# Slot-major layout for the transposed feature buffer XT, with full 128-row Gram matmuls

A Trainium2 kernel in raw Bass, reviewed for correctness before it was run.

## The reference

~~~python
import numpy as np
import jax
import jax.numpy as jnp
def _softmax(x, axis=-1):
    return jax.nn.softmax(x, axis=axis)
def _gelu(x):
    return jax.nn.gelu(x, approximate=True)
def _silu(x):
    return jax.nn.silu(x)
def _sigmoid(x):
    return jax.nn.sigmoid(x)
def _layernorm(x, axis=-1, eps=1e-05):
    m = jnp.mean(x, axis=axis, keepdims=True)
    v = jnp.var(x, axis=axis, keepdims=True)
    return (x - m) / jnp.sqrt(v + eps)
def _scatter_add(tgt, idx, src, axis=0):
    return tgt.at[idx].add(src)
def _segment_sum(src, seg, n):
    return jax.ops.segment_sum(src, seg, n)
kernel_name = 'mk_dlrm_tower_d1_rec_r8_4ba464'
def setup_inputs(seed: int=0):
    np.random.seed(seed)
    _w = jnp.asarray
    def _rec_inputs():
        import jax
        import jax.numpy as jnp
        _tk = jax.random.key(seed)
        ids = jnp.stack([jax.random.randint(jax.random.fold_in(_tk, 200 + f), (512,), 0, v, jnp.int32) for f, v in enumerate([125000, 1000, 1250, 1250, 1250, 1000, 1250, 1000, 1250, 1000, 12500, 12500, 1000, 12500, 1250, 1250, 12500, 12500, 1000, 1250, 12500, 1250, 12500, 12500, 1000, 1000])], axis=1)
        tbl_0 = 0.05 * jax.random.normal(jax.random.fold_in(_tk, 500 + 0), (125000, 128), jnp.float32)
        tbl_1 = 0.05 * jax.random.normal(jax.random.fold_in(_tk, 500 + 1), (1000, 128), jnp.float32)
        tbl_2 = 0.05 * jax.random.normal(jax.random.fold_in(_tk, 500 + 2), (1250, 128), jnp.float32)
        tbl_3 = 0.05 * jax.random.normal(jax.random.fold_in(_tk, 500 + 3), (1250, 128), jnp.float32)
        tbl_4 = 0.05 * jax.random.normal(jax.random.fold_in(_tk, 500 + 4), (1250, 128), jnp.float32)
        tbl_5 = 0.05 * jax.random.normal(jax.random.fold_in(_tk, 500 + 5), (1000, 128), jnp.float32)
        tbl_6 = 0.05 * jax.random.normal(jax.random.fold_in(_tk, 500 + 6), (1250, 128), jnp.float32)
        tbl_7 = 0.05 * jax.random.normal(jax.random.fold_in(_tk, 500 + 7), (1000, 128), jnp.float32)
        tbl_8 = 0.05 * jax.random.normal(jax.random.fold_in(_tk, 500 + 8), (1250, 128), jnp.float32)
        tbl_9 = 0.05 * jax.random.normal(jax.random.fold_in(_tk, 500 + 9), (1000, 128), jnp.float32)
        tbl_10 = 0.05 * jax.random.normal(jax.random.fold_in(_tk, 500 + 10), (12500, 128), jnp.float32)
        tbl_11 = 0.05 * jax.random.normal(jax.random.fold_in(_tk, 500 + 11), (12500, 128), jnp.float32)
        tbl_12 = 0.05 * jax.random.normal(jax.random.fold_in(_tk, 500 + 12), (1000, 128), jnp.float32)
        tbl_13 = 0.05 * jax.random.normal(jax.random.fold_in(_tk, 500 + 13), (12500, 128), jnp.float32)
        tbl_14 = 0.05 * jax.random.normal(jax.random.fold_in(_tk, 500 + 14), (1250, 128), jnp.float32)
        tbl_15 = 0.05 * jax.random.normal(jax.random.fold_in(_tk, 500 + 15), (1250, 128), jnp.float32)
        tbl_16 = 0.05 * jax.random.normal(jax.random.fold_in(_tk, 500 + 16), (12500, 128), jnp.float32)
        tbl_17 = 0.05 * jax.random.normal(jax.random.fold_in(_tk, 500 + 17), (12500, 128), jnp.float32)
        tbl_18 = 0.05 * jax.random.normal(jax.random.fold_in(_tk, 500 + 18), (1000, 128), jnp.float32)
        tbl_19 = 0.05 * jax.random.normal(jax.random.fold_in(_tk, 500 + 19), (1250, 128), jnp.float32)
        tbl_20 = 0.05 * jax.random.normal(jax.random.fold_in(_tk, 500 + 20), (12500, 128), jnp.float32)
        tbl_21 = 0.05 * jax.random.normal(jax.random.fold_in(_tk, 500 + 21), (1250, 128), jnp.float32)
        tbl_22 = 0.05 * jax.random.normal(jax.random.fold_in(_tk, 500 + 22), (12500, 128), jnp.float32)
        tbl_23 = 0.05 * jax.random.normal(jax.random.fold_in(_tk, 500 + 23), (12500, 128), jnp.float32)
        tbl_24 = 0.05 * jax.random.normal(jax.random.fold_in(_tk, 500 + 24), (1000, 128), jnp.float32)
        tbl_25 = 0.05 * jax.random.normal(jax.random.fold_in(_tk, 500 + 25), (1000, 128), jnp.float32)
        _rk = jax.random.fold_in(_tk, 7)
        r_dense_x = -0.000514642 + 1.00011 * jax.random.normal(jax.random.fold_in(_rk, 101), (512, 128), jnp.float32)
        W_top1 = 0.0456912 * jax.random.normal(jax.random.fold_in(_tk, 801), (479, 512), jnp.float32)
        W_top2 = 0.0441942 * jax.random.normal(jax.random.fold_in(_tk, 802), (512, 256), jnp.float32)
        W_top3 = 0.0625 * jax.random.normal(jax.random.fold_in(_tk, 803), (256, 1), jnp.float32)
        b_top1 = jnp.zeros((512,), jnp.float32)
        b_top2 = jnp.zeros((256,), jnp.float32)
        return (r_dense_x, ids, tbl_0, tbl_1, tbl_2, tbl_3, tbl_4, tbl_5, tbl_6, tbl_7, tbl_8, tbl_9, tbl_10, tbl_11, tbl_12, tbl_13, tbl_14, tbl_15, tbl_16, tbl_17, tbl_18, tbl_19, tbl_20, tbl_21, tbl_22, tbl_23, tbl_24, tbl_25, W_top1, b_top1, W_top2, b_top2, W_top3)
    r_dense_x, ids, tbl_0, tbl_1, tbl_2, tbl_3, tbl_4, tbl_5, tbl_6, tbl_7, tbl_8, tbl_9, tbl_10, tbl_11, tbl_12, tbl_13, tbl_14, tbl_15, tbl_16, tbl_17, tbl_18, tbl_19, tbl_20, tbl_21, tbl_22, tbl_23, tbl_24, tbl_25, W_top1, b_top1, W_top2, b_top2, W_top3 = _rec_inputs()
    def _L0_rec_setup():
        import jax, jax.numpy as jnp
        import numpy as np
        F = 26
        D = 128
        B = 2048
        _TRIU_I, _TRIU_J = np.triu_indices(F + 1, k=1)
        _TRIU_I = jnp.asarray(_TRIU_I)
        _TRIU_J = jnp.asarray(_TRIU_J)
        key = jax.random.key(seed)
        k1, k2 = jax.random.split(key)
        sparse_x = jax.random.normal(k1, (B, F, D), dtype=jnp.float32)
        dense_x = jax.random.normal(k2, (B, D), dtype=jnp.float32)
        return {'sparse_x': sparse_x, 'dense_x': dense_x}
    _L0_rec_all = _L0_rec_setup()
    _L0_rec_in = {k: v for k, v in _L0_rec_all.items() if k in ()}
    del _L0_rec_all
    return {'r_dense_x': r_dense_x, 'ids': ids, 'tbl_0': tbl_0, 'tbl_1': tbl_1, 'tbl_2': tbl_2, 'tbl_3': tbl_3, 'tbl_4': tbl_4, 'tbl_5': tbl_5, 'tbl_6': tbl_6, 'tbl_7': tbl_7, 'tbl_8': tbl_8, 'tbl_9': tbl_9, 'tbl_10': tbl_10, 'tbl_11': tbl_11, 'tbl_12': tbl_12, 'tbl_13': tbl_13, 'tbl_14': tbl_14, 'tbl_15': tbl_15, 'tbl_16': tbl_16, 'tbl_17': tbl_17, 'tbl_18': tbl_18, 'tbl_19': tbl_19, 'tbl_20': tbl_20, 'tbl_21': tbl_21, 'tbl_22': tbl_22, 'tbl_23': tbl_23, 'tbl_24': tbl_24, 'tbl_25': tbl_25, 'W_top1': W_top1, 'b_top1': b_top1, 'W_top2': W_top2, 'b_top2': b_top2, 'W_top3': W_top3}
def reference(r_dense_x, ids, tbl_0, tbl_1, tbl_2, tbl_3, tbl_4, tbl_5, tbl_6, tbl_7, tbl_8, tbl_9, tbl_10, tbl_11, tbl_12, tbl_13, tbl_14, tbl_15, tbl_16, tbl_17, tbl_18, tbl_19, tbl_20, tbl_21, tbl_22, tbl_23, tbl_24, tbl_25, W_top1, b_top1, W_top2, b_top2, W_top3):
    import jax
    import jax.numpy as jnp
    def _L0_rec_ref(sparse_x, dense_x):
        import jax, jax.numpy as jnp
        import numpy as np
        F = 26
        D = 128
        B = 2048
        _TRIU_I, _TRIU_J = np.triu_indices(F + 1, k=1)
        _TRIU_I = jnp.asarray(_TRIU_I)
        _TRIU_J = jnp.asarray(_TRIU_J)
        combined = jnp.concatenate([sparse_x, dense_x[:, None, :]], axis=1)
        interact = jnp.einsum('bfd,bgd->bfg', combined, combined)
        return interact[:, _TRIU_I, _TRIU_J]
    e = jnp.stack([tbl_0[ids[:, 0]], tbl_1[ids[:, 1]], tbl_2[ids[:, 2]], tbl_3[ids[:, 3]], tbl_4[ids[:, 4]], tbl_5[ids[:, 5]], tbl_6[ids[:, 6]], tbl_7[ids[:, 7]], tbl_8[ids[:, 8]], tbl_9[ids[:, 9]], tbl_10[ids[:, 10]], tbl_11[ids[:, 11]], tbl_12[ids[:, 12]], tbl_13[ids[:, 13]], tbl_14[ids[:, 14]], tbl_15[ids[:, 15]], tbl_16[ids[:, 16]], tbl_17[ids[:, 17]], tbl_18[ids[:, 18]], tbl_19[ids[:, 19]], tbl_20[ids[:, 20]], tbl_21[ids[:, 21]], tbl_22[ids[:, 22]], tbl_23[ids[:, 23]], tbl_24[ids[:, 24]], tbl_25[ids[:, 25]]], axis=1)
    z = _L0_rec_ref(e, r_dense_x)
    z = z.reshape(z.shape[0], -1)
    h = jnp.concatenate([z, r_dense_x], axis=1)
    h = jnp.maximum(h @ W_top1 + b_top1, 0.0)
    h = jnp.maximum(h @ W_top2 + b_top2, 0.0)
    y = h @ W_top3
    return y
_drawn_inputs = setup_inputs
def setup_inputs(seed=0):
    import zlib
    import numpy as np
    out = dict(_drawn_inputs(seed))
    spreads = {'b_top1': (0.0, 0.1), 'b_top2': (0.0, 0.1)}
    factors = {}
    for name, (base, spread) in spreads.items():
        noise = np.random.default_rng([zlib.crc32(name.encode()), seed]).standard_normal(out[name].shape)
        drawn = base * np.exp(spread * noise) if base else spread * noise
        out[name] = jnp.asarray(drawn.astype(out[name].dtype))
    for name, factor in factors.items():
        out[name] = (out[name] * factor).astype(out[name].dtype)
    return out
~~~

## The kernel before

This version passed the check below.

~~~python
from contextlib import ExitStack
import concourse.bass as bass
from concourse import mybir
F32 = mybir.dt.float32
F16 = mybir.dt.float16
BF16 = mybir.dt.bfloat16
U32 = mybir.dt.uint32
I32 = mybir.dt.int32
I16 = mybir.dt.int16
ALU = mybir.AluOpType
ACT = mybir.ActivationFunctionType
P = 128
BATCH = 512
D = 128
TILES = BATCH // P
NTAB = 26
NVEC = NTAB + 1
SLOTS = 32
FIRST = 7
FEW = [(a, g) for g in range(FIRST) for a in range(g)]
QUAD = 4
NCOL = NVEC - FIRST
PART_COLS = NCOL // 4
BATCHES = 4
BSAMP = P // BATCHES
SPARE = SLOTS - NVEC
FEW_PER_CHUNK = 4 * SPARE
FEW_CHUNKS = -(-len(FEW) // FEW_PER_CHUNK)
FEW_COLS = (FEW_CHUNKS - 1) * P + SLOTS
FEW_PARTS = 3
FEW_GO = len(FEW) // FEW_PARTS
assert len(FEW) == FEW_PARTS * FEW_GO and FEW_CHUNKS == 2 and len(FEW) - FEW_PER_CHUNK <= SPARE
GRAM_ROWS = SLOTS * (QUAD - 1) + NVEC
H1, H2 = 512, 256
HC1, HC2 = H1 // P, H2 // P
BANK = 512
WARM_UP = 9
PER_TILE = 0
LATE = 3
BEFORE_L2 = [LATE + PER_TILE - 1] * (TILES - 2) + [1]
RING = 3
HOT = [1, 5, 7, 9, 12, 18]
HOT_ROWS = 1000
HOT_PARTS = 125
CHUNKS = HOT_ROWS // HOT_PARTS
PADDED_ROWS = P * CHUNKS
COLD = [f for f in range(NTAB) if f not in HOT]
GROUP_SIZES = [3, 4, 4, 4, 3, 2, 1]
SLOT_FIELD = [NTAB] + COLD + HOT
TURNED = 1 + len(COLD)
GROUPS = [list(range(sum(GROUP_SIZES[:g]), sum(GROUP_SIZES[:g + 1]))) for g in range(len(GROUP_SIZES))]
assert GROUPS[-1][-1] == TURNED - 1
NG = len(GROUPS)
FEW_AFTER = 2
def build(nc, x, ids, hot_ids_in, hot_tables, tables, w1_pairs, w1_dense, b1, w2, b2, w3, out):
    n_hot = len(HOT)
    assert all(t.shape[0] == PADDED_ROWS for t in hot_tables)
    with ExitStack() as ctx:
        def sb(name, shape, dt):
            return ctx.enter_context(nc.sbuf_tensor(name, shape, dt))
        def psum(name, shape, dt=F32):
            return ctx.enter_context(nc.psum_tensor(name, shape, dt))
        def sem(name):
            return ctx.enter_context(nc.semaphore(name))
        idx = sb("idx", [P, TILES, NTAB], U32)
        rows = sb("rows", [P, TILES, TURNED, D], F32)
        ident = sb("ident", [P, P], F32)
        XT = sb("XT", [P, BATCH, SLOTS], F32)
        denseT = sb("denseT", [P, BATCH], F32)
        few = sb("few", [P, TILES, FEW_COLS], F32)
        few_prod = sb("few_prod", [P, 2, D], F32)
        PAIRS = sb("PAIRS", [P, PART_COLS, BATCH], F32)
        W1P = sb("W1P", [P, PART_COLS, H1], F32)
        W1D = sb("W1D", [P, H1], F32)
        W2 = sb("W2", [P, HC1, H2], F32)
        W3 = sb("W3", [P, HC2], F32)
        B1 = sb("B1", [P, HC1], F32)
        B2 = sb("B2", [P, HC2], F32)
        h1 = sb("h1", [P, HC1, P], F32)
        h2 = sb("h2", [P, HC2, P], F32)
        y = sb("y", [1, BATCH], F32)
        hot_tab = [sb(f"hot_tab{i}", [P, CHUNKS * D], F32) for i in range(RING)]
        hot_rest = [sb(f"hot_rest{i}", [P, CHUNKS * D], F32) for i in range(2)]
        hot_low = [sb(f"hot_low{i}", [P, CHUNKS * D], BF16) for i in range(2)]
        hot_ids = sb("hot_ids", [P, n_hot, BATCH], I16)
        onehot = [sb(f"onehot{i}", [P, CHUNKS, BATCH], BF16) for i in range(2)]
        first_row_i = sb("first_row_i", [P, 1], I32)
        first_row = sb("first_row", [P, 1], F32)
        turn_ps = [psum(f"turn_ps{i}", [P, BANK]) for i in range(2)]
        gram_ps = psum("gram_ps", [P, 4, BANK])
        h1_ps = psum("h1_ps", [P, HC1, P])
        h2_ps = psum("h2_ps", [P, BANK])
        idx_in = sem("idx_in")
        dense_in = sem("dense_in")
        w1_in = sem("w1_in")
        w2_in = sem("w2_in")
        bias_in = sem("bias_in")
        hot_in = [sem(f"hot_in{i}") for i in range(RING)]
        ids_first_in = sem("ids_first_in")
        ids_rest_in = sem("ids_rest_in")
        gathered = [sem(f"gathered{g}") for g in range(NG)]
        ident_zero = sem("ident_zero")
        ident_ready = sem("ident_ready")
        iota_ready = sem("iota_ready")
        first_row_ready = sem("first_row_ready")
        padding_clear = sem("padding_clear")
        few_cleared = sem("few_cleared")
        rest_ready = sem("rest_ready")
        low_ready = sem("low_ready")
        onehot_ready = sem("onehot_ready")
        turned = sem("turned")
        turn_read = {"act": sem("turn_read_act"), "dve": sem("turn_read_dve")}
        gram_ready = sem("gram_ready")
        few_step = sem("few_step")
        pairs_zero = sem("pairs_zero")
        pairs_act = sem("pairs_act")
        pairs_dve = sem("pairs_dve")
        h1_sum = sem("h1_sum")
        h1_ready = sem("h1_ready")
        h2_sum = sem("h2_sum")
        h2_ready = sem("h2_ready")
        h1_ready_dve = sem("h1_ready_dve")
        h2_ready_dve = sem("h2_ready_dve")
        y_sum = sem("y_sum")
        y_ready = sem("y_ready")
        stored = sem("stored")
        block = ctx.enter_context(nc.Block())
        whole, by_tile = range(n_hot - PER_TILE), range(n_hot - PER_TILE, n_hot)
        fills, early = [], [("turn", 0, g) for g in range(NG)]
        for n in whole:
            fills.append(("hot", n, 0, TILES))
            if n:
                fills.append(early.pop(0))
        for n in by_tile:
            fills += [early.pop(0), ("hot", n, 0, 1)]
        fills += early
        n_first = len(fills)
        between = [[] for _ in range(TILES)]
        late = [[] for _ in range(TILES)]
        for t in range(TILES - 1):
            turns = [("turn", t + 1, g) for g in range(NG)]
            hots = [("hot", n, t + 1, t + 2) for n in by_tile]
            between[t] = hots[:1] + turns[:-LATE]
            late[t] = hots[1:] + turns[-LATE:]
        for t in range(TILES):
            fills += [("few", t)] + between[t] + late[t]
        fill_no = {item: i for i, item in enumerate(fills)}
        shared = between[0] + sum(late, [])
        reader = ["act" if i < n_first or item in shared[1::2] else "dve" for i, item in enumerate(fills)]
        few_bank = {t: turn_ps[fill_no[("few", t)] % 2] for t in range(TILES)}
        other_bank = turn_ps[1 - fill_no[("few", TILES - 1)] % 2]
        def fill_bank(i):
            early = [turn_ps[0][:], turn_ps[1][:], gram_ps[:, 0, :], gram_ps[:, 1, :]]
            return early[i % 4] if i < n_first else turn_ps[i % 2][:]
        def bank_before(i):
            if i < n_first:
                return i - 4
            return max([j for j in range(n_first) if j % 4 == i % 2], default=-1) if i - 2 < n_first else i - 2
        def wait_emptied(eng, upto):
            for who in ("act", "dve"):
                count = reader[:upto + 1].count(who)
                if count:
                    eng.wait_ge(turn_read[who], count)
        def fills_for_tile(t):
            return max(i for i, item in enumerate(fills)
                       if (item[2] <= t < item[3] if item[0] == "hot" else item[0] == "turn" and item[1] == t))
        def hot_done(n):
            return max(i for i, item in enumerate(fills) if item[:2] == ("hot", n)) + 1
        def gather_count(g):
            return sum(1 for s in GROUPS[g] if s > 0)
        @block.sync
        def _(sp):
            def load_hot(n):
                if n >= RING:
                    sp.wait_ge(turned, hot_done(n - RING))
                sp.dma_start(hot_tab[n % RING][:], hot_tables[n].rearrange("(p c) d -> p (c d)", c=CHUNKS)) \
                    .then_inc(hot_in[n % RING], 16)
            sp.dma_start(idx[:], ids.bitcast(U32).rearrange("(t p) f -> p t f", p=P)).then_inc(idx_in, 16)
            sp.dma_start(hot_ids[:, 0, :], hot_ids_in[:, 0, :]).then_inc(ids_first_in, 16)
            load_hot(0)
            sp.dma_start(hot_ids[:, 1:n_hot, :], hot_ids_in[:, 1:n_hot, :]).then_inc(ids_rest_in, 16)
            load_hot(1)
            sp.dma_start(rows[:, :, 0, :], x.rearrange("(t p) d -> p t d", p=P)).then_inc(dense_in, 16)
            for n in range(2, n_hot - 1):
                load_hot(n)
            sp.dma_start(W1P[:], w1_pairs).then_inc(w1_in, 16)
            sp.dma_start(W1D[:], w1_dense).then_inc(w1_in, 16)
            load_hot(n_hot - 1)
            sp.dma_start(B1[:], b1).then_inc(bias_in, 16)
            sp.dma_start(B2[:], b2).then_inc(bias_in, 16)
            sp.dma_start(W2[:], w2.rearrange("(c p) n -> p c n", p=P)).then_inc(w2_in, 16)
            sp.dma_start(W3[:], w3).then_inc(w2_in, 16)
            sp.wait_ge(y_ready, TILES)
            sp.dma_start(out.rearrange("b o -> o b"), y[:]).then_inc(stored, 16)
            sp.wait_ge(stored, 16)
        @block.gpsimd
        def _(pool):
            pool.wait_ge(ident_zero, 1)
            pool.affine_select(out=ident[:], in_=ident[:], compare_op=ALU.not_equal, fill=1.0, base=0,
                               pattern=[[-1, P]], channel_multiplier=1).then_inc(ident_ready, 1)
            pool.iota(first_row_i[:], pattern=[[1, 1]], base=0, channel_multiplier=-CHUNKS).then_inc(iota_ready, 1)
            nc.gpsimd.memset(few[:], 0.0).then_inc(few_cleared, 1)
            pool.wait_ge(idx_in, 16)
            for t in range(TILES):
                for g in range(NG):
                    if t:
                        pool.wait_ge(gathered[g], 16 * gather_count(g) * t)
                    for s in GROUPS[g]:
                        if s:
                            f = SLOT_FIELD[s]
                            pool.indirect_dma_start(
                                rows[:, t, s, :], None, tables[f],
                                bass.IndirectOffsetOnAxis(ap=idx[:, t, f:f + 1], axis=0)) \
                                .then_inc(gathered[g], 16)
        def empty_bank(eng, copy, i):
            eng.wait_ge(turned, i + 1)
            ps = fill_bank(i)
            item = fills[i]
            if item[0] == "hot":
                _, n, a, b = item
                copy(XT[:, a * P:b * P, TURNED + n], ps[:, 0:(b - a) * P]).then_inc(turn_read[reader[i]], 1)
                return
            _, t, g = item
            s0, n = GROUPS[g][0], len(GROUPS[g])
            here = slice(t * P, (t + 1) * P)
            if s0 == 0:
                copy(denseT[:, here], ps[:, 0:P])
            copy(XT[:, here, s0:s0 + n].rearrange("d s f -> d f s"),
                 ps[:, 0:n * P].rearrange("d (f s) -> d f s", f=n)).then_inc(turn_read[reader[i]], 1)
        def h1_out(t, n):
            if t == TILES - 1:
                return [h1_ps[:, 0, :], gram_ps[:, 0, 0:P], other_bank[:, 0:P], few_bank[t][:, 0:P]][n]
            return h1_ps[:, n, :]
        def h2_out(t, n):
            if t == TILES - 1 and n == 1:
                return gram_ps[:, 2, 0:P]
            return h2_ps[:, n * P:(n + 1) * P]
        def y_out(t):
            return gram_ps[0:1, 1, 0:P] if t == TILES - 1 else h2_ps[0:1, H2:H2 + P]
        def move_pairs(eng, copy, t, i, quads, done):
            eng.wait_ge(gram_ready, BATCHES * t + i + 1)
            banks = gram_ps[:, 2 * (i % 2):2 * (i % 2) + 2, 0:QUAD * QUAD * NCOL]
            b0 = t * P + i * BSAMP
            for j in quads:
                for s in range(4):
                    cols = slice(j * NCOL + s * PART_COLS, j * NCOL + (s + 1) * PART_COLS)
                    src = banks[32 * j:32 * j + NVEC].rearrange("a k (q n) -> a k q n", q=QUAD)[:, :, :, cols]
                    dst = PAIRS[32 * s:32 * s + NVEC, :, b0:b0 + BSAMP] \
                        .rearrange("a n (k q j) -> a k q j n", q=QUAD, j=QUAD)[:, :, :, j, :]
                    last = copy(dst, src)
            last.then_inc(done, 1)
        @block.scalar
        def _(act):
            def copy(dst, src):
                return nc.scalar.copy(dst, src)
            def relu1(t, n):
                nc.scalar.activation(h1[:, n, :], h1_out(t, n), ACT.Relu,
                                     bias=B1[:, n:n + 1]).then_inc(h1_ready, 1)
            def relu2(t, n):
                nc.scalar.activation(h2[:, n, :], h2_out(t, n), ACT.Relu,
                                     bias=B2[:, n:n + 1]).then_inc(h2_ready, 1)
            def keep_y(t):
                act.wait_ge(y_sum, t + 1)
                copy(y[0:1, t * P:(t + 1) * P], y_out(t)).then_inc(y_ready, 1)
            def zero_pairs(a, b):
                zeros = few[:, 0:1, 0:P].broadcast_to([P, b - a, P])
                for c in range(TILES):
                    cols = slice(c * P, (c + 1) * P)
                    last = nc.scalar.activation(PAIRS[:, a:b, cols], zeros, ACT.Identity)
                last.then_inc(pairs_zero, 1)
            act.wait_ge(few_cleared, 1)
            zero_pairs(0, PART_COLS // 2)
            zero_pairs(PART_COLS // 2, PART_COLS)
            for i in range(n_first):
                empty_bank(act, copy, i)
            for t in range(TILES):
                for i in range(BATCHES):
                    move_pairs(act, copy, t, i, (0, 1), pairs_act)
                    if 0 < t < TILES - 1 and i == 0:
                        keep_y(t - 1)
                if t == TILES - 1:
                    break
                for item in between[t]:
                    if reader[fill_no[item]] == "act":
                        empty_bank(act, copy, fill_no[item])
                if t == 0:
                    act.wait_ge(bias_in, 32)
                act.wait_ge(h1_sum, t + 1)
                for n in range(HC1):
                    relu1(t, n)
                for k, item in enumerate(late[t]):
                    if t == TILES - 2 and item is late[t][-1]:
                        keep_y(t)
                    if reader[fill_no[item]] == "act":
                        empty_bank(act, copy, fill_no[item])
                    if k == BEFORE_L2[t] - 1:
                        act.wait_ge(h2_sum, t + 1)
                        for n in range(HC2):
                            relu2(t, n)
            for n in (0, 2):
                act.wait_ge(h1_sum, t + n + 1)
                relu1(t, n)
            act.wait_ge(h2_sum, t + 1)
            relu2(t, 0)
            keep_y(t)
        @block.vector
        def _(dve):
            def copy(dst, src):
                return nc.vector.tensor_copy(dst, src)
            def few_pairs(t, part):
                if part == 0:
                    dve.wait_ge(few_cleared, 1)
                    if t == 0:
                        dve.wait_ge(pairs_zero, 2)
                    dve.wait_ge(dense_in, 16)
                for g in range(NG):
                    if GROUPS[g][0] < FIRST:
                        dve.wait_ge(gathered[g], 16 * gather_count(g) * (t + 1))
                for i in range(part * FEW_GO, (part + 1) * FEW_GO):
                    a, g = FEW[i]
                    step = len(FEW) * t + i
                    if step >= 2:
                        dve.wait_ge(few_step, step - 1)
                    col = few_place(i)[1] * P + few_place(i)[0]
                    nc.vector.tensor_tensor_reduce(
                        out=few_prod[:, step % 2, :], in0=rows[:, t, a, :], in1=rows[:, t, g, :], scale=1.0,
                        scalar=0.0, op0=ALU.mult, op1=ALU.add,
                        accum_out=few[:, t, col:col + 1]).then_inc(few_step, 1)
            def add_few(t):
                here = slice(t * P, (t + 1) * P)
                dve.wait_ge(pairs_act, BATCHES * (t + 1))
                dve.wait_ge(pairs_dve, BATCHES * (t + 1))
                dve.wait_ge(turned, fill_no[("few", t)] + 1)
                nc.vector.tensor_tensor(PAIRS[:, 0, here], PAIRS[:, 0, here], few_bank[t][:, 0:P], ALU.add)
                nc.vector.tensor_tensor(PAIRS[0:SLOTS, 1, here], PAIRS[0:SLOTS, 1, here],
                                        few_bank[t][0:SLOTS, P:2 * P], ALU.add).then_inc(turn_read["dve"], 1)
            def relu_dve(t, n):
                dve.wait_ge(h1_sum, t + n + 1)
                nc.vector.tensor_scalar(h1[:, n, :], h1_out(t, n), B1[:, n:n + 1], 0.0,
                                        ALU.add, ALU.max).then_inc(h1_ready_dve, 1)
            def relu_last(t):
                dve.wait_ge(h2_sum, t + 2)
                nc.vector.tensor_scalar(h2[:, 1, :], h2_out(t, 1), B2[:, 1:2], 0.0,
                                        ALU.add, ALU.max).then_inc(h2_ready_dve, 1)
            nc.vector.memset(ident[:], 0.0).then_inc(ident_zero, 1)
            dve.wait_ge(iota_ready, 1)
            copy(first_row[:], first_row_i[:]).then_inc(first_row_ready, 1)
            nc.vector.memset(XT[:, :, NVEC:SLOTS], 0.0).then_inc(padding_clear, 1)
            part = slice(0, HOT_PARTS)
            for n in range(n_hot):
                b = n % 2
                tab = hot_tab[n % RING][part, :]
                if n >= 2:
                    dve.wait_ge(turned, hot_done(n - 2))
                if n == 0:
                    dve.wait_ge(first_row_ready, 1)
                dve.wait_ge(ids_rest_in if n else ids_first_in, 16)
                for k in range(CHUNKS):
                    nc.vector.tensor_scalar(onehot[b][part, k, :], hot_ids[part, n, :], first_row[part, 0:1], float(k),
                                            ALU.add, ALU.is_equal).then_inc(onehot_ready, 1)
                dve.wait_ge(hot_in[n % RING], 16 * (n // RING + 1))
                high = tab.bitcast(BF16)[:, 1::2]
                nc.vector.tensor_tensor(hot_rest[b][part, :], tab, high, ALU.subtract).then_inc(rest_ready, 1)
                dve.wait_ge(rest_ready, n + 1)
                mid = hot_rest[b][part, :].bitcast(BF16)[:, 1::2]
                nc.vector.tensor_tensor(hot_low[b][part, :], hot_rest[b][part, :], mid,
                                        ALU.subtract).then_inc(low_ready, 1)
            for part in range(FEW_PARTS):
                few_pairs(0, part)
            for t in range(TILES):
                for i in range(BATCHES):
                    move_pairs(dve, copy, t, i, (2, 3), pairs_dve)
                add_few(t)
                if t == TILES - 1:
                    break
                for k, item in enumerate(between[t] + late[t]):
                    if reader[fill_no[item]] == "dve":
                        empty_bank(dve, copy, fill_no[item])
                    if 1 <= k <= FEW_PARTS:
                        few_pairs(t + 1, k - 1)
            dve.wait_ge(bias_in, 32)
            relu_dve(t, 1)
            relu_dve(t, 3)
            relu_last(t)
        @block.tensor
        def _(pe):
            pe.wait_ge(ident_ready, 1)
            for _ in range(WARM_UP):
                nc.tensor.matmul(h2_ps[:, 0:P], ident[:], ident[:], start=True, stop=True)
            def bank_free(i):
                if bank_before(i) >= 0:
                    wait_emptied(pe, bank_before(i))
            def fill(item):
                i = fill_no[item]
                ps = fill_bank(i)
                bank_free(i)
                if item[0] == "hot":
                    _, n, lo, hi = item
                    b = n % 2
                    ps = ps[:, 0:(hi - lo) * P]
                    part = slice(0, HOT_PARTS)
                    words = [hot_tab[n % RING][part, :].bitcast(BF16), hot_rest[b][part, :].bitcast(BF16)]
                    pe.wait_ge(hot_in[n % RING], 16 * (n // RING + 1))
                    for which in range(3):
                        if which == 1:
                            pe.wait_ge(rest_ready, n + 1)
                        if which == 2:
                            pe.wait_ge(low_ready, n + 1)
                        for k in range(CHUNKS):
                            if which == 0:
                                pe.wait_ge(onehot_ready, CHUNKS * n + k + 1)
                            if which < 2:
                                w = words[which][:, 2 * k * D + 1:2 * (k + 1) * D:2]
                            else:
                                w = hot_low[b][part, k * D:(k + 1) * D]
                            last = nc.tensor.matmul(ps, w, onehot[b][part, k, lo * P:hi * P],
                                                    start=(which == 0 and k == 0), stop=(which == 2 and k == CHUNKS - 1))
                    last.then_inc(turned, 1)
                    return
                _, t, g = item
                if gather_count(g):
                    pe.wait_ge(gathered[g], 16 * gather_count(g) * (t + 1))
                if GROUPS[g][0] == 0:
                    pe.wait_ge(dense_in, 16)
                for k, s in enumerate(GROUPS[g]):
                    last = nc.tensor.transpose(ps[:, k * P:(k + 1) * P], rows[:, t, s, :], ident[:])
                last.then_inc(turned, 1)
            def turn_few(t):
                i = fill_no[("few", t)]
                bank_free(i)
                pe.wait_ge(few_step, len(FEW) * (t + 1))
                nc.tensor.transpose(few_bank[t][:, 0:P], few[:, t, 0:P], ident[:])
                nc.tensor.transpose(few_bank[t][0:SLOTS, P:2 * P], few[:, t, P:FEW_COLS], ident[:]).then_inc(turned, 1)
            def gram(t, i):
                if i == 0:
                    wait_emptied(pe, max(n_first - 1, fills_for_tile(t)))
                b = BATCHES * t + i
                if b >= 2:
                    pe.wait_ge(pairs_act, b - 1)
                    pe.wait_ge(pairs_dve, b - 1)
                for q in range(BSAMP // QUAD):
                    s0 = t * P + i * BSAMP + q * QUAD
                    four = XT[:, s0:s0 + QUAD, :]
                    o = (q % QUAD) * QUAD * NCOL
                    last = nc.tensor.matmul(gram_ps[0:GRAM_ROWS, 2 * (i % 2) + q // QUAD, o:o + QUAD * NCOL],
                                            four.rearrange("d s f -> d (s f)")[:, 0:GRAM_ROWS], four[:, :, FIRST:NVEC],
                                            start=True, stop=True)
                last.then_inc(gram_ready, 1)
            def layer1_dense(t, n):
                nc.tensor.matmul(h1_out(t, n), W1D[:, n * P:(n + 1) * P], denseT[:, t * P:(t + 1) * P],
                                 start=True, stop=False)
            def layer1_pairs(t, n):
                order = list(range(FEW_CHUNKS, PART_COLS)) + list(range(FEW_CHUNKS))
                for k in order:
                    if n == 0 and k == order[0]:
                        pe.wait_ge(pairs_act, BATCHES * (t + 1))
                        pe.wait_ge(pairs_dve, BATCHES * (t + 1))
                    if n == 0 and k == 0:
                        wait_emptied(pe, fill_no[("few", t)])
                    last = nc.tensor.matmul(h1_out(t, n), W1P[:, k, n * P:(n + 1) * P], PAIRS[:, k, t * P:(t + 1) * P],
                                            start=False, stop=(k == order[-1]))
                if t == TILES - 1 or n == HC1 - 1:
                    last.then_inc(h1_sum, 1)
            def layer2(t):
                if t:
                    pe.wait_ge(y_ready, t)
                final = t == TILES - 1
                order = [(n, k) for n in range(HC2) for k in range(HC1)]
                if final:
                    order = [(n, k) for k in range(HC1) for n in range(HC2)]
                for n, k in order:
                    if n == 0 and final and k % 2:
                        pe.wait_ge(h1_ready_dve, k // 2 + 1)
                    elif n == 0:
                        pe.wait_ge(h1_ready, HC1 * t + (k // 2 if final else k) + 1)
                    last = nc.tensor.matmul(h2_out(t, n), W2[:, k, n * P:(n + 1) * P],
                                            h1[:, k, :], start=(k == 0), stop=(k == HC1 - 1))
                    if k == HC1 - 1 and (final or n == HC2 - 1):
                        last.then_inc(h2_sum, 1)
            def layer3(t):
                final = t == TILES - 1
                for k in range(HC2):
                    if final and k == 1:
                        pe.wait_ge(h2_ready_dve, 1)
                    elif k == 0:
                        pe.wait_ge(h2_ready, HC2 * t + (1 if final else HC2))
                    last = nc.tensor.matmul(y_out(t), W3[:, k:k + 1], h2[:, k, :],
                                            start=(k == 0), stop=(k == HC2 - 1))
                last.then_inc(y_sum, 1)
            for item in fills[:n_first]:
                fill(item)
            pe.wait_ge(padding_clear, 1)
            for t in range(TILES):
                if t:
                    turn_few(t)
                for i in range(BATCHES):
                    gram(t, i)
                    if 0 < t < TILES - 1 and i == 0:
                        layer3(t - 1)
                    if t == 0 and i == FEW_AFTER:
                        turn_few(t)
                if t == TILES - 1:
                    break
                fill(between[t][0])
                if t == 0:
                    pe.wait_ge(w1_in, 32)
                if t:
                    pe.wait_ge(h1_ready, HC1 * t)
                for n in range(HC1):
                    layer1_dense(t, n)
                    layer1_pairs(t, n)
                    for item in between[t][n + 1:n + 2]:
                        fill(item)
                for item in late[t][:BEFORE_L2[t]]:
                    fill(item)
                if t == 0:
                    pe.wait_ge(w2_in, 32)
                layer2(t)
                for item in late[t][BEFORE_L2[t]:]:
                    if t == TILES - 2 and item is late[t][-1]:
                        layer3(t)
                    fill(item)
            pe.wait_ge(pairs_act, BATCHES * (t + 1) - 1)
            pe.wait_ge(pairs_dve, BATCHES * (t + 1) - 1)
            for n in range(HC1 - 1):
                layer1_dense(t, n)
            for n in range(HC1):
                if n == HC1 - 1:
                    layer1_dense(t, n)
                layer1_pairs(t, n)
            layer2(t)
            layer3(t)
def few_place(i):
    chunk, i = divmod(i, FEW_PER_CHUNK)
    quadrant, row = divmod(i, SPARE)
    return SLOTS * quadrant + NVEC + row, chunk
def pair_rows():
    rows = []
    slot = {f: s for s, f in enumerate(SLOT_FIELD)}
    n = 0
    for i in range(NVEC):
        for j in range(i + 1, NVEC):
            a, g = sorted((slot[i], slot[j]))
            if g < FIRST:
                rows.append((*few_place(FEW.index((a, g))), n))
            else:
                s, k = divmod(g - FIRST, PART_COLS)
                rows.append((32 * s + a, k, n))
            n += 1
    return rows, n
def kernel(**inputs):
    import numpy as _np
    import concourse.bacc as _bacc
    from concourse import mybir as _mybir
    from concourse.bass_utils import run_bass_kernel_spmd as _run
    nc = _bacc.Bacc("TRN2", target_bir_lowering=False, num_devices=1)
    arrays, args = {}, {}
    def give(name, a):
        a = _np.ascontiguousarray(a)
        arrays[f"in_{name}_dram"] = a
        args[name] = nc.dram_tensor(f"in_{name}_dram", a.shape, _mybir.dt.from_np(a.dtype), kind="ExternalInput").ap()
        return args[name]
    x = give("r_dense_x", inputs["r_dense_x"])
    ids = give("ids", inputs["ids"])
    hot_ids = _np.ascontiguousarray(_np.asarray(inputs["ids"]).T[HOT]).view(_np.int16)[:, ::2]
    hot_ids = give("hot_ids", _np.broadcast_to(hot_ids, (P, *hot_ids.shape)))
    tables = [give(f"tbl_{f}", inputs[f"tbl_{f}"]) for f in range(NTAB)]
    fill_up = _np.zeros((PADDED_ROWS - HOT_ROWS, D), _np.float32)
    hot_tables = [give(f"hot_{f}", _np.concatenate([_np.asarray(inputs[f"tbl_{f}"]), fill_up])) for f in HOT]
    w1 = _np.asarray(inputs["W_top1"])
    where, n_pairs = pair_rows()
    p, k, r = (_np.array(c) for c in zip(*where))
    w1_pairs = _np.zeros((P, PART_COLS, H1), w1.dtype)
    w1_pairs[p, k] = w1[r]
    w1p = give("w1_pairs", w1_pairs)
    w1d = give("w1_dense", w1[n_pairs:])
    b1 = give("b_top1", _np.asarray(inputs["b_top1"]).reshape(HC1, P).T)
    w2 = give("W_top2", inputs["W_top2"])
    b2 = give("b_top2", _np.asarray(inputs["b_top2"]).reshape(HC2, P).T)
    w3 = give("W_top3", _np.asarray(inputs["W_top3"]).reshape(HC2, P).T)
    out = nc.dram_tensor("out_0_dram", (BATCH, 1), _mybir.dt.float32, kind="ExternalOutput").ap()
    build(nc, x, ids, hot_ids, hot_tables, tables, w1p, w1d, b1, w2, b2, w3, out)
    r = _run(nc, [arrays], core_ids=[0])
    return r.results[0]["out_0_dram"]
~~~

## The change

The transposed feature vectors are stored with the slot as the outer free dimension and the sample as the inner one. Each bank evacuation then writes contiguous runs of samples instead of single words 32 elements apart. The Gram matmuls still take four samples at a time, through a permuted view of `XT` that restores sample-then-slot order. The stationary operand is now the whole 4 x 32 block, so the Gram output covers 128 partitions instead of 123, and the rest of the pipeline is unchanged.

~~~diff
--- before.py
+++ after.py
@@ -29,9 +29,9 @@
 FEW_COLS = (FEW_CHUNKS - 1) * P + SLOTS
 FEW_PARTS = 3
 FEW_GO = len(FEW) // FEW_PARTS
 assert len(FEW) == FEW_PARTS * FEW_GO and FEW_CHUNKS == 2 and len(FEW) - FEW_PER_CHUNK <= SPARE
-GRAM_ROWS = SLOTS * (QUAD - 1) + NVEC
+GRAM_ROWS = SLOTS * QUAD
 H1, H2 = 512, 256
 HC1, HC2 = H1 // P, H2 // P
 BANK = 512
 WARM_UP = 9
@@ -64,9 +64,9 @@
             return ctx.enter_context(nc.semaphore(name))
         idx = sb("idx", [P, TILES, NTAB], U32)
         rows = sb("rows", [P, TILES, TURNED, D], F32)
         ident = sb("ident", [P, P], F32)
-        XT = sb("XT", [P, BATCH, SLOTS], F32)
+        XT = sb("XT", [P, SLOTS, BATCH], F32)
         denseT = sb("denseT", [P, BATCH], F32)
         few = sb("few", [P, TILES, FEW_COLS], F32)
         few_prod = sb("few_prod", [P, 2, D], F32)
         PAIRS = sb("PAIRS", [P, PART_COLS, BATCH], F32)
@@ -217,16 +217,16 @@
             ps = fill_bank(i)
             item = fills[i]
             if item[0] == "hot":
                 _, n, a, b = item
-                copy(XT[:, a * P:b * P, TURNED + n], ps[:, 0:(b - a) * P]).then_inc(turn_read[reader[i]], 1)
+                copy(XT[:, TURNED + n, a * P:b * P], ps[:, 0:(b - a) * P]).then_inc(turn_read[reader[i]], 1)
                 return
             _, t, g = item
             s0, n = GROUPS[g][0], len(GROUPS[g])
             here = slice(t * P, (t + 1) * P)
             if s0 == 0:
                 copy(denseT[:, here], ps[:, 0:P])
-            copy(XT[:, here, s0:s0 + n].rearrange("d s f -> d f s"),
+            copy(XT[:, s0:s0 + n, here],
                  ps[:, 0:n * P].rearrange("d (f s) -> d f s", f=n)).then_inc(turn_read[reader[i]], 1)
         def h1_out(t, n):
             if t == TILES - 1:
                 return [h1_ps[:, 0, :], gram_ps[:, 0, 0:P], other_bank[:, 0:P], few_bank[t][:, 0:P]][n]
@@ -344,9 +344,9 @@
                                         ALU.add, ALU.max).then_inc(h2_ready_dve, 1)
             nc.vector.memset(ident[:], 0.0).then_inc(ident_zero, 1)
             dve.wait_ge(iota_ready, 1)
             copy(first_row[:], first_row_i[:]).then_inc(first_row_ready, 1)
-            nc.vector.memset(XT[:, :, NVEC:SLOTS], 0.0).then_inc(padding_clear, 1)
+            nc.vector.memset(XT[:, NVEC:SLOTS, :], 0.0).then_inc(padding_clear, 1)
             part = slice(0, HOT_PARTS)
             for n in range(n_hot):
                 b = n % 2
                 tab = hot_tab[n % RING][part, :]
@@ -439,12 +439,12 @@
                     pe.wait_ge(pairs_act, b - 1)
                     pe.wait_ge(pairs_dve, b - 1)
                 for q in range(BSAMP // QUAD):
                     s0 = t * P + i * BSAMP + q * QUAD
-                    four = XT[:, s0:s0 + QUAD, :]
+                    four = XT[:, :, s0:s0 + QUAD].rearrange("d f s -> d s f")
                     o = (q % QUAD) * QUAD * NCOL
                     last = nc.tensor.matmul(gram_ps[0:GRAM_ROWS, 2 * (i % 2) + q // QUAD, o:o + QUAD * NCOL],
-                                            four.rearrange("d s f -> d (s f)")[:, 0:GRAM_ROWS], four[:, :, FIRST:NVEC],
+                                            four, four[:, :, FIRST:NVEC],
                                             start=True, stop=True)
                 last.then_inc(gram_ready, 1)
             def layer1_dense(t, n):
                 nc.tensor.matmul(h1_out(t, n), W1D[:, n * P:(n + 1) * P], denseT[:, t * P:(t + 1) * P],
~~~

## The check

The check is the build for the chip, then a run in the instruction-level simulator with its race detector on. The run must end, and the outputs must be finite and agree with the reference within bounds. The ways it can end:

A. it passes
B. a data race: two accesses to the same memory (SBUF, PSUM or DRAM) that nothing orders, a PSUM bank conflict among them
C. a semaphore race: a wait that different increments can meet, or an increment or clear that is not ordered with a wait and can change what the wait sees
D. deadlock or hang: instructions wait on each other for ever, whether the build finds the cycle, the simulator stops, or the run times out
E. NaN or inf turns up in an output or on the way
F. wrong values: finite, but they differ from the reference by more than the check allows
G. a read of memory that was never written or still holds another tile's data, or an access out of bounds
H. the build refuses the kernel: no space, an operand or instruction that the hardware rules do not allow, or a check of the builder such as low-precision accumulation
I. the chip stops the program with an error

## The review, before the run

**Gram operands (highest risk).** `four = XT[:, :, s0:s0 + QUAD].rearrange("d f s -> d s f")` has free dims sample (count 4, step 1) and slot (count 32, step 512).
- Flattened, stationary column 32*s + f is slot f of sample s, the same order as the old `"d s f -> d (s f)"` view.
- The moving operand `four[:, :, FIRST:NVEC]` flattens to 4 x 20 = 80 columns, sample outer, matching `o:o + QUAD * NCOL`.
- `move_pairs` reads `banks[32 * j:32 * j + NVEC]` and splits `(q n)` with q=4, so its indices still hold.

**Stationary operand with two free dims.** The two dims cannot merge into one step, so `lhsT` is now [128, 4, 32]. The old code passed a 2-D slice, and no other stationary operand here has two free dims.
- The moving side already had two free dims against a 2-D output and built.
- The Trainium skill's SBUF page says later dims of an operand are plain step/count pairs along the partition. It reports measured stationary operands with such a later step.
- Step 512 fits the 16-bit field, and 128 columns is the array width. The fast-weight-load step limit does not apply to fp32.
- What remains is a possible builder shape check on `lhsT`, which the code cannot rule out.

**Uninitialised reads.** The fourth sample's slots 27 to 31 are now loaded too.
- `memset(XT[:, NVEC:SLOTS, :], 0.0)` covers 5 x 512 elements, every sample.
- PE executes `pe.wait_ge(padding_clear, 1)` before the first Gram.
- Slots 0 to 20 come from the groups (3+4+4+4+3+2+1 = 21), and 21 to 26 from the six hot copies over all 512 samples.

**XT write/read order.** `n_first` is 6 hot + 7 turn fills = 13.
- `gram(t, 0)` runs `wait_emptied(pe, max(n_first - 1, fills_for_tile(t)))`, which counts both readers' increments through the last fill of that tile.
- The group writes for tile t+1 wait on `turned` from transposes that PE issues after all four Grams of tile t, so interleaving tiles in memory adds no overlap in time for them.
- ACT and DVE may empty neighbouring groups of one tile together. They write disjoint slots, and in the old layout those writes were interleaved more finely and still passed.

**Copy shapes.** `XT[:, s0:s0 + n, here]` is [128, n, 128] and matches `"d (f s) -> d f s"` with f=n. The hot copy is [128, 512] from one full bank. `denseT` is unchanged.

**PSUM.** Output rows 123 to 127 are new.
- 123 rows already touched all four quadrants, so the region cleared by `start=True` is the same.
- Each Gram matmul is a complete group of 80 columns. Four of them fill 320 of 512 columns in a bank.
- Reuse is guarded by `pairs_act` and `pairs_dve` at b - 1, with bank pairs alternating on `i % 2`.
- The early fills in `gram_ps` banks 0 and 1 are emptied before `gram(0, 0)`.
- In the last tile, bank 0 is reused after both counts reach 15, which covers batch i=2, its last Gram user. Bank 2 is written in layer 2, after the counts reach 16.
- The five extra rows hold zeros that no pair copy reads.

**Semaphores and deadlock.** No increment, wait or engine order changed. Each fill still gives one `turned` and one `turn_read` increment.

**Space and numerics.** `XT` stays 64 KiB per partition. Every Gram value used is the same fp32 dot product over the same 128 terms.

**Least trusted place.** The unflattened `four` passed as `lhsT`. The likely cost is speed: both Gram operands now step 2048 bytes between inner elements.

Chances: A 86%, B 2%, C 0.5%, D 0.5%, E 0.5%, F 2%, G 1%, H 7%, I 0.5%.

Forecast: A.

## The result

The version was refused by the build.

~~~text
AssertionError: matmul: the stationary operand (lhsT) lowers to [[16384, 128], [1, 4], [512, 32]], which must be a [K, M] pattern with exactly one free dimension (got 3 dims including the partition dim); slice or rearrange lhsT so its free dims merge (the compiler back end: "RHS AP can only have one free dimension")
  line 582, in kernel: build(nc, x, ids, hot_ids, hot_tables, tables, w1p, w1d, b1, w2, b2, w3, out)
  line 385, in build: @block.tensor
  line 497, in _: gram(t, i)
  line 445, in gram: last = nc.tensor.matmul(gram_ps[0:GRAM_ROWS, 2 * (i % 2) + q // QUAD, o:o + QUAD * NCOL],
~~~

## The repair

A later version passed the same check. Against the failing version:

~~~diff
--- before.py
+++ after.py
@@ -30,7 +30,7 @@
 FEW_PARTS = 3
 FEW_GO = len(FEW) // FEW_PARTS
 assert len(FEW) == FEW_PARTS * FEW_GO and FEW_CHUNKS == 2 and len(FEW) - FEW_PER_CHUNK <= SPARE
-GRAM_ROWS = SLOTS * QUAD
+GRAM_ROWS = SLOTS * (QUAD - 1) + NVEC
 H1, H2 = 512, 256
 HC1, HC2 = H1 // P, H2 // P
 BANK = 512
@@ -39,13 +39,13 @@
 LATE = 3
 BEFORE_L2 = [LATE + PER_TILE - 1] * (TILES - 2) + [1]
 RING = 3
-HOT = [1, 5, 7, 9, 12, 18]
+HOT = [1, 5, 7, 9, 12, 18, 24]
 HOT_ROWS = 1000
 HOT_PARTS = 125
 CHUNKS = HOT_ROWS // HOT_PARTS
 PADDED_ROWS = P * CHUNKS
 COLD = [f for f in range(NTAB) if f not in HOT]
-GROUP_SIZES = [3, 4, 4, 4, 3, 2, 1]
+GROUP_SIZES = [3, 4, 4, 4, 2, 2, 1]
 SLOT_FIELD = [NTAB] + COLD + HOT
 TURNED = 1 + len(COLD)
 GROUPS = [list(range(sum(GROUP_SIZES[:g]), sum(GROUP_SIZES[:g + 1]))) for g in range(len(GROUP_SIZES))]
@@ -65,7 +65,7 @@
         idx = sb("idx", [P, TILES, NTAB], U32)
         rows = sb("rows", [P, TILES, TURNED, D], F32)
         ident = sb("ident", [P, P], F32)
-        XT = sb("XT", [P, SLOTS, BATCH], F32)
+        XT = sb("XT", [P, BATCH, SLOTS], F32)
         denseT = sb("denseT", [P, BATCH], F32)
         few = sb("few", [P, TILES, FEW_COLS], F32)
         few_prod = sb("few_prod", [P, 2, D], F32)
@@ -218,14 +218,14 @@
             item = fills[i]
             if item[0] == "hot":
                 _, n, a, b = item
-                copy(XT[:, TURNED + n, a * P:b * P], ps[:, 0:(b - a) * P]).then_inc(turn_read[reader[i]], 1)
+                copy(XT[:, a * P:b * P, TURNED + n], ps[:, 0:(b - a) * P]).then_inc(turn_read[reader[i]], 1)
                 return
             _, t, g = item
             s0, n = GROUPS[g][0], len(GROUPS[g])
             here = slice(t * P, (t + 1) * P)
             if s0 == 0:
                 copy(denseT[:, here], ps[:, 0:P])
-            copy(XT[:, s0:s0 + n, here],
+            copy(XT[:, here, s0:s0 + n].rearrange("d s f -> d f s"),
                  ps[:, 0:n * P].rearrange("d (f s) -> d f s", f=n)).then_inc(turn_read[reader[i]], 1)
         def h1_out(t, n):
             if t == TILES - 1:
@@ -345,7 +345,7 @@
             nc.vector.memset(ident[:], 0.0).then_inc(ident_zero, 1)
             dve.wait_ge(iota_ready, 1)
             copy(first_row[:], first_row_i[:]).then_inc(first_row_ready, 1)
-            nc.vector.memset(XT[:, NVEC:SLOTS, :], 0.0).then_inc(padding_clear, 1)
+            nc.vector.memset(XT[:, :, NVEC:SLOTS], 0.0).then_inc(padding_clear, 1)
             part = slice(0, HOT_PARTS)
             for n in range(n_hot):
                 b = n % 2
@@ -440,10 +440,10 @@
                     pe.wait_ge(pairs_dve, b - 1)
                 for q in range(BSAMP // QUAD):
                     s0 = t * P + i * BSAMP + q * QUAD
-                    four = XT[:, :, s0:s0 + QUAD].rearrange("d f s -> d s f")
+                    four = XT[:, s0:s0 + QUAD, :]
                     o = (q % QUAD) * QUAD * NCOL
                     last = nc.tensor.matmul(gram_ps[0:GRAM_ROWS, 2 * (i % 2) + q // QUAD, o:o + QUAD * NCOL],
-                                            four, four[:, :, FIRST:NVEC],
+                                            four.rearrange("d s f -> d (s f)")[:, 0:GRAM_ROWS], four[:, :, FIRST:NVEC],
                                             start=True, stop=True)
                 last.then_inc(gram_ready, 1)
             def layer1_dense(t, n):
~~~

## Which parts matter

Each of these was run through the same check:

- the repair without its part at lines 33 to 33 (from `GRAM_ROWS = SLOTS * QUAD`) of the failing version: passed the check
- only the part of the repair at lines 33 to 33 (from `GRAM_ROWS = SLOTS * QUAD`) of the failing version: was refused by the build ("AssertionError: matmul output partition dimension mismatch: expected 128 (lhsT free dimension), but got 123 /   line 582, in kernel: build(nc, x, ids, hot_ids, hot_tables, tables, w1p, w1d, b1, w2, b2, w3, out) /   line 385, in build: @block.tensor")
- only the part of the repair at lines 42 to 42 (from `HOT = [1, 5, 7, 9, 12, 18]`) of the failing version: was refused by the build ("AssertionError:  /   line 52, in <module>: assert GROUPS[-1][-1] == TURNED - 1")
- only the part of the repair at lines 48 to 68 (from `GROUP_SIZES = [3, 4, 4, 4, 3, 2, 1]`) of the failing version: was refused by the build ("AssertionError:  /   line 52, in <module>: assert GROUPS[-1][-1] == TURNED - 1")
- only the part of the repair at lines 221 to 221 (from `copy(XT[:, TURNED + n, a * P:b * P], ps[:, 0:(b - a) * P]).then_inc(tu`) of the failing version: was refused by the build ("IndexError: slice (Some(0), Some(512), None) for dimension 1 is out of range [0, 32] for [128, 32, 512] /   line 582, in kernel: build(nc, x, ids, hot_ids, hot_tables, tables, w1p, w1d, b1, w2, b2, w3, out) /   line 252, in build: @block.scalar")
- only the part of the repair at lines 228 to 228 (from `copy(XT[:, s0:s0 + n, here],`) of the failing version: was refused by the build ("IndexError: slice (Some(0), Some(128), None) for dimension 1 is out of range [0, 32] for [128, 32, 512] /   line 582, in kernel: build(nc, x, ids, hot_ids, hot_tables, tables, w1p, w1d, b1, w2, b2, w3, out) /   line 252, in build: @block.scalar")

## Why

**The fault.** Two changed lines make it together. The buffer became slot-major:

`XT = sb("XT", [P, SLOTS, BATCH], F32)`

The Gram matmul then took its stationary operand as a permuted view of that buffer:

`four = XT[:, :, s0:s0 + QUAD].rearrange("d f s -> d s f")`

That view was passed bare as `lhsT`, in `four, four[:, :, FIRST:NVEC],`.

**The arithmetic.** One partition row of `XT` is 32 x 512 = 16384 elements, which is the partition step in the message. The sample dim has step 1 and count 4. The slot dim has step 512 and count 32. The lowered pattern is therefore `[[16384, 128], [1, 4], [512, 32]]`, exactly as printed.

Two free dims, each of count above 1, merge only if the outer step equals the inner step times the inner count. Here that would need 1 = 512 x 32 = 16384. In the other order it would need 512 = 1 x 4. Neither holds, so no ordering of four samples by 32 slots is a single run in this layout. The builder demands "exactly one free dimension" and stops at the matmul in `gram`.

In the old layout the sample dim had step 32 and count 4, and the slot dim step 1 and count 32. Since 32 = 1 x 32, `four.rearrange("d s f -> d (s f)")` gave one run of 128 elements, from which 123 were sliced.

The message concerns only the stationary side. The moving operand of the version before, 4 samples at step 32 by 20 slots at step 1, does not merge either, and that version passed.

**What cures it.** Two parts of the repair do:
- the return to `XT = sb("XT", [P, BATCH, SLOTS], F32)`;
- the flattened stationary operand `four.rearrange("d s f -> d (s f)")[:, 0:GRAM_ROWS]`, with `four = XT[:, s0:s0 + QUAD, :]`.

This is a cure: the operand really is one contiguous run again. The two evacuation copies and the padding memset change only to follow the layout. Each copy reverted alone failed with an `IndexError` on `[128, 32, 512]`, in the scalar block. Neither run reached the matmul, so they show only that these edits belong with the layout.

**What has nothing to do with it.**
- `GRAM_ROWS`: the repair without this part passed, so 128 rows are fine once the operand is flat. Reverting it alone met a different refusal, "expected 128 (lhsT free dimension), but got 123", because the unsliced `four` still supplies 128 columns.
- `HOT` and `GROUP_SIZES`: these move one table from the gathered set to the hot set. The version before passed with six hot fields in the same layout, so the seventh is not needed. Taken separately, the `HOT` part and the part holding `GROUP_SIZES` stopped at `assert GROUPS[-1][-1] == TURNED - 1`. The first gives 20 against 19 and the second 19 against 20, so those runs say nothing about the matmul.

**Not settled.** The `XT` declaration shares a part with `GROUP_SIZES`, and the `four`/`lhsT` lines and the memset were not run alone. The six-field old layout with 128 rows is not run. No run shows whether the slot-major version would have been correct past this check.

## On a chip

The kernel would not reach a chip by this route: the message attributes the rule to the compiler back end ("RHS AP can only have one free dimension"). Nothing shown says what the silicon would do with such a stationary operand; the Trainium skill's "SBUF — State Buffer" page reports stationary reads with a later step of one row, but does not say that two unmergeable free dims are accepted.

## The review in hindsight

The review found the right operand and the right property: "The two dims cannot merge into one step, so `lhsT` is now [128, 4, 32]." It named this the least trusted place, then gave H only 7% and forecast A.

The review kept a builder shape check on `lhsT` open as a doubt. The step that went wrong was to discount that doubt by analogy: "The moving side already had two free dims against a 2-D output and built." This assumed that the stationary operand follows the moving operand's rule, and nothing in the code supported that. The measured later step it cited from the SBUF page was likewise read as covering two unmergeable free dims, which the page does not state.

The old matmul line carried a warning. It flattened the stationary use with `four.rearrange("d s f -> d (s f)")` and left the moving use `four[:, :, FIRST:NVEC]` unflattened. Every other stationary operand in the kernel also had one free dim, as the review itself noted. With no accepted example in the file, the new form deserved far more weight on H.

Its checks of column order, padding coverage, semaphore counts and the 128-row output were not contradicted. The run with 128 rows in the old layout passed.

## What to carry to other kernels

When a change swaps the free dims of a buffer that feeds a matmul, write out the step and count of the stationary operand after every slice and rearrange. For a matmul like this one, without `perf_mode=DoubleRow`, this builder demands that they merge into one: for free dims of count above 1, the outer step must equal the inner step times the inner count. A moving operand with two free dims that builds is no evidence for the stationary side. If old code flattens one operand and not the other, find out why before dropping the flattening.
